# A change to a kernel

A Trainium2 kernel in raw Bass. Each change is traced through the code before it is run; then its result is given, and at the end why.

## The inputs

From the reference program:

~~~python
kernel_name = 'mk_audio_tower_d1_tok_aud1d768_r4_21a514'
~~~

The reference program's inputs, by name, type and shape:

~~~text
x: float32 [64, 4000]
L0_tok_conv_w0: float32 [128, 1, 10]
L0_tok_ln_g0: float32 [128]
L0_tok_ln_b0: float32 [128]
L0_tok_conv_w1: float32 [128, 128, 3]
L0_tok_ln_g1: float32 [128]
L0_tok_ln_b1: float32 [128]
L0_tok_conv_w2: float32 [128, 128, 3]
L0_tok_ln_g2: float32 [128]
L0_tok_ln_b2: float32 [128]
L0_tok_conv_w3: float32 [128, 128, 3]
L0_tok_ln_g3: float32 [128]
L0_tok_ln_b3: float32 [128]
L0_tok_conv_w4: float32 [128, 128, 3]
L0_tok_ln_g4: float32 [128]
L0_tok_ln_b4: float32 [128]
L0_tok_conv_w5: float32 [128, 128, 2]
L0_tok_ln_g5: float32 [128]
L0_tok_ln_b5: float32 [128]
L0_tok_conv_w6: float32 [128, 128, 2]
L0_tok_ln_g6: float32 [128]
L0_tok_ln_b6: float32 [128]
L0_tok_fln_g: float32 [128]
L0_tok_fln_b: float32 [128]
L0_tok_proj_w: float32 [128, 192]
L0_tok_proj_b: float32 [192]
L0_attn_w_qkv: float32 [576, 192]
L0_attn_w_proj: float32 [192, 192]
L0_attn_b_proj: float32 [192]
L0_ffn_router_w: float32 [192, 8]
L0_ffn_w_gate: float32 [8, 192, 192]
L0_ffn_w_up: float32 [8, 192, 192]
L0_ffn_w_down: float32 [8, 192, 192]
L0_ffn_ws_gate: float32 [192, 768]
L0_ffn_ws_up: float32 [192, 768]
L0_ffn_ws_down: float32 [768, 192]
L0_ffn_sg_w: float32 [192, 1]
L0_ffn_sg_b: float32 [1]
~~~

## The kernel

This version passes the check below. Parts that the changes do not touch are left out, as marked.

~~~python
from contextlib import ExitStack
from math import sqrt
import numpy as np
import concourse.bass as bass
from concourse import mybir
ALU = mybir.AluOpType
ACT = mybir.ActivationFunctionType
F32 = mybir.dt.float32
BF16 = mybir.dt.bfloat16
F32R = mybir.dt.float32r
I32 = mybir.dt.int32
U32 = mybir.dt.uint32
AX = mybir.AxisListType
P = 128
# ... lines 15 to 20 left out
ROUND = 2 * GROUP
# ... lines 22 to 27 left out
PARTS = 3
class Layer:
    def __init__(self, n, taps, pos, row, per_chunk, chunks, first_tap):
        self.n, self.taps, self.pos, self.row = n, taps, pos, row
        self.per_chunk = per_chunk
        self.chunks = chunks
        self.cols = per_chunk * pos
        self.w = self.cols // 4
        self.first_tap = first_tap
# ... lines 37 to 44 left out
TOK = BATCH * L6.pos
TT = TOK // P
SEQ = L6.pos
D, HEADS, DH = 192, 12, 16
KD = D // 96
LANDMARKS = 64
# ... lines 51 to 57 stand in the diff
        self.eng, self.sem, self.base, self.n = eng, sem, 0, 0
    def done(self, ins):
        ins.then_inc(self.sem, 1)
        self.n += 1
    def settle(self):
        self.eng.wait_ge(self.sem, self.base + self.n)
    def at(self, base):
# ... lines 65 to 71 left out
        steps.done(nc.vector.scalar_tensor_tensor(out=u, in0=t, scalar=-0.5, in1=y, op0=ALU.mult, op1=ALU.mult))
        steps.settle()
        steps.done(nc.vector.scalar_tensor_tensor(out=y, in0=u, scalar=1.5, in1=y, op0=ALU.add, op1=ALU.mult))
# ... lines 75 to 86 left out
    rows = lambda l, s: step("rows", l, s)
# ... lines 88 to 94 left out
    def first(batch):
        return step("first", 0, batch // GROUP, batch % GROUP)
# ... lines 97 to 172 left out
    out, bank, held = [], 0, None
# ... lines 174 to 193 left out
    def __init__(self, rounds, per):
        self.pair = AHEAD + per["pair"] * rounds
        self.conv, self.sets = per["conv"] * rounds, per["norm"] * rounds
        self.scale, self.gelu = per["scale"] * rounds, per["gelu"] * rounds
# ... lines 198 to 201 left out
def conv_tower(nc, io, res, top):
    body, per = round_plan(False)
    last, _ = round_plan(True)
    sem = lambda n: top.enter_context(nc.semaphore(n))
# ... lines 206 to 223 left out
    scaled = sem("scaled")
# ... lines 225 to 227 left out
    ident, h6, lnp = res["ident"], res["h6"], res["lnp"]
    with ExitStack() as ctx:
        sb = lambda n, s, d=F32: ctx.enter_context(nc.sbuf_tensor(n, s, d))
        ps = ctx.enter_context(nc.psum_tensor("ps", [P, 8, 512], F32))
        ypair = [ps[:, 0:2, :], ps[:, 2:4, :]]
        spread = [ps[:, 4, :], ps[:, 5, :]]
# ... lines 234 to 264 left out
        rows = sb("rows", [96, 2, 400], BF16)
# ... lines 266 to 292 left out
        def batch_taken(plan, r, o, batch, of=0):
# ... lines 294 to 320 left out
        with nc.Block() as block:
# ... lines 322 to 405 left out
                def first(b, bank):
                    for h in range(2):
                        mm = pe.matmul(ypair[bank][:, h, 0:400], w0_stack[:, :],
                                       win[:, b * POS0 + h * 400:b * POS0 + h * 400 + 400], start=True, stop=True)
                    mm.then_inc(y_ready, 1)
# ... lines 411 to 475 left out
            def _(act):
                act.wait_ge(w_in, 48)
                def first(s, p, b, pair):
                    act.wait_ge(y_ready, pair + 1)
                    act.activation(h0[:, s, p, 0:POS0].rearrange("p (h t) -> p h t", h=2), ypair[b][:, :, 0:400],
                                   ACT.Gelu, scale=lnp[:, 0:1], bias=lnp[:, 1:2]).then_inc(y_taken, 1)
# ... lines 482 to 485 left out
                def run(plan, r, o):
                    for what, l, s, p, n in plan:
                        L = LAYERS.get(l)
# ... lines 489 to 508 left out
            def _(dve):
# ... lines 510 to 580 left out
                def run(plan, r, o):
                    for what, l, s, p, n in plan:
                        L = LAYERS.get(l)
# ... lines 584 to 615 left out
                            nc.vector.tensor_tensor(h, h, spread[n["scale"] % 2][:, 0:L.cols].rearrange(
                                "p (b t) -> p b t", t=L.pos), ALU.mult).then_inc(scaled, 1)
# ... lines 618 to 620 left out
                with dve.Fori(1, ROUNDS - 1) as r:
                    steps.at(start + each * r)
                    run(body, r, Origin(r, per))
                    assert steps.n == each
# ... lines 625 to 635 stand in the diff
        at, out = 0, {}
        for i in rows:
            out[i] = slice(at, at + self.width(i))
            at += self.width(i)
        return out, at
    def by_term(self, buffers, i):
        batch = next(n for n, rows in enumerate(self.batches) if i in rows)
        places, wide = self.places(self.batches[batch])
        full = buffers[batch][:, 0:self.terms * wide].rearrange("p (k n) -> p k n", k=self.terms)[:, :, places[i]]
# ... lines 645 to 660 stand in the diff
    def after(self, *jobs, times=1):
        add = lambda f: sum(f(j) for j in jobs)
        return Before(self.jobs + len(jobs) * times, self.sums + add(lambda j: len(j.batches)) * times, self.reduced + add(lambda j: len(j.reduced)) * times,
                      self.copied + add(lambda j: j.copied()) * times, self.pooled + add(lambda j: j.pooled) * times)
# ... lines 665 to 684 left out
def attention(nc, io, res, top):
    sem = lambda n: top.enter_context(nc.semaphore(n))
# ... lines 687 to 692 left out
    qkv_copied = [sem("qkv_copied0"), sem("qkv_copied1")]
    scores_ready = sem("scores_ready")
    exp_done = sem("exp_done")
    peaks = sem("peaks")
    eye_ready = sem("eye_ready")
# ... lines 698 to 700 left out
    row_done = sem("row_done")
    copied = sem("copied")
    cubic_ready = sem("cubic_ready")
    share_ready = sem("share_ready")
# ... lines 705 to 710 stand in the diff
    ident, h6, lnp, hidden = (res[k] for k in ("ident", "h6", "lnp", "hidden"))
    pick_ready = sem("pick_ready")
    pick_copied = res["pick_copied"] = sem("pick_copied")
    with ExitStack() as ctx:
        sb = lambda n, s, d=F32: ctx.enter_context(nc.sbuf_tensor(n, s, d))
        pick_f = sb("pick_f", [EXPERTS + 1, PICK_TILES, P])
        pt = ctx.enter_context(nc.psum_tensor("pt", [P, 4, 1024], F32))
        proj_w, qkv_w, out_w, proj_b, out_b = (res[k] for k in ("proj_w", "qkv_w", "out_w", "proj_b", "out_b"))
# ... lines 719 to 722 left out
        rowt = sb("rowt", [P, 2, HL * R * DH])
        for_pe = sb("for_pe", [P, 3 * HL * R * DH])
# ... lines 725 to 740 stand in the diff
        warm = sb("a_warm", [P, 1])
# ... lines 742 to 768 stand in the diff
                    pt[odd * BATCH:(odd + 1) * BATCH, 2 + t % 2, half * 512:half * 512 + 3 * HL * DH])
        def heads_turned(positions, half):
# ... lines 771 to 773 left out
        def pooled_row(job, i):
            at = job.places(job.by_pool)[0][i].start * job.terms
            size = job.width(i) * job.terms
            return from_pool[:, at:at + size].rearrange("p (a b k) -> p a b k", a=job.first(i).shape[1], k=job.terms)
        with nc.Block() as block:
            @block.tensor
            def _(pe):
# ... lines 781 to 796 left out
                for t in range(TT):
                    for n in range(2):
                        if t >= 2:
                            pe.wait_ge(qkv_copied[n], 2 * (t - 1))
                        for k in range(KD):
                            mm = pe.matmul(pt[:, 2 + t % 2, n * 512:n * 512 + 288], xhat_t[:, k, t * P:(t + 1) * P],
                                           qkv_w[:, k, n * 288:(n + 1) * 288], start=(k == 0), stop=(k == KD - 1))
                    mm.then_inc(qkv_ready, 1)
                def sums(job, at):
# ... lines 806 to 820 stand in the diff
                    sums(closing, at_iteration(n).after(squaring))
                sums(applying, at_applying)
                pe.wait_ge(out_lanes, 1)
                for i in range(SEQ):
                    at = i % (SEQ // 2) * P
                    mm = pe.transpose(pt[0:96, i // (SEQ // 2), at:at + P], attn[:, i, :], ident[:, :])
# ... lines 827 to 829 left out
                for t in range(TT):
                    for k in range(KD):
                        mm = pe.matmul(pt[:, 2 + t // 4, (t % 4 // 2) * 512 + (t % 2) * D:(t % 4 // 2) * 512 + (t % 2) * D + D],
# ... lines 833 to 835 left out
            def _(pool):
                pool.memset(eye[:, :, :], 0.0).then_inc(eye_ready, 1)
                pool.wait_ge(eye_ready, 1)
                pool.affine_select(out=eye[:, :, :], in_=eye[:, :, :], compare_op=ALU.not_equal, fill=1.0, base=0,
                                   pattern=[[1, R], [-1, R]], channel_multiplier=0).then_inc(eye_ready, 1)
# ... lines 841 to 846 stand in the diff
                starts = [[P, PICK_TILES], [1, P]]
# ... lines 848 to 852 left out
                def multiply(job, at):
# ... lines 854 to 856 left out
                    for i in job.sum_pe_pool:
                        pool.tensor_tensor(job.by_term(sum_buffers, i), job.first(i), job.second(i),
                                           ALU.mult).then_inc(pool_multiplied, 1)
                    for i in job.by_pool:
                        pool.tensor_tensor(pooled_row(job, i), job.first(i), job.second(i), ALU.mult).then_inc(pool_multiplied, 1)
# ... lines 862 to 869 stand in the diff
                with pool.Fori(0, PINV_ITERS) as n:
                    multiply(squaring, at_iteration(n))
# ... lines 872 to 875 left out
            def _(act):
# ... lines 877 to 885 left out
                def copies(job, at):
                    def mirror(rows):
                        for i in rows:
                            if i in job.mirrors():
                                act.wait_ge(row_done, at.reduced + job.reduced.index(i) + 1)
# ... lines 891 to 918 stand in the diff
                    act.copy(*heads_turned(0, half)).then_inc(heads_ready, 1)
            @block.vector
            def _(dve):
# ... lines 922 to 942 left out
                nc.vector.tensor_copy(xhat_t[:, :, :].rearrange("p k (i b) -> p k b i", i=SEQ),
# ... lines 944 to 960 stand in the diff
                            settled = steps.base + steps.n
                        if m >= 1:
                            dve.wait_ge(a_steps, settled - (m < n))
                            nc.vector.tensor_reduce(job.out(job.by_vector[m - 1]), ready, AX.X, ALU.add).then_inc(row_done, 1)
                        ready = products
                    for m, i in enumerate(job.by_pool):
                        dve.wait_ge(pool_multiplied, at.pooled + len(job.sum_pe_pool) + m + 1)
                        nc.vector.tensor_reduce(job.out(i), pooled_row(job, i), AX.X, ALU.add).then_inc(row_done, 1)
                    dve.wait_ge(row_done, at.reduced + len(job.reduced))
                    dve.wait_ge(copied, at.copied + job.copied())
                for t in range(TT):
                    dve.wait_ge(qkv_ready, t + 1)
                    for odd in range(2):
# ... lines 974 to 980 stand in the diff
                steps.settle()
                square = [P, HL, SEQ, SEQ]
# ... lines 983 to 991 left out
                steps.done(nc.vector.reciprocal(flat(rden), flat(den)))
                steps.settle()
# ... lines 994 to 1002 stand in the diff
                steps.settle()
                steps.done(nc.vector.scalar_tensor_tensor(out=den[:, :, :], in0=smat[:, :, 1:R, 0], scalar=ROOT, in1=den[:, :, :],
# ... lines 1005 to 1009 left out
                steps.done(nc.vector.tensor_reduce(scale[:, 0:1], padsum[:, :], AX.X, ALU.max))
                steps.settle()
# ... lines 1012 to 1025 stand in the diff
                    out=heads(e1), in0=heads(e2), scalar=scale[:, 1:2],
                    in1=eye[:, :, :].rearrange("p i j -> p (i j)").unsqueeze(1).broadcast_to([P, HL, R * R]),
                    op0=ALU.mult, op1=ALU.add).then_inc(e_ready, 1)
                dve.wait_ge(e_ready, 1)
                start = steps.n
# ... lines 1031 to 1045 stand in the diff
                dve.wait_ge(turned, 4)
                steps.done(nc.vector.tensor_copy(*heads_turned(1, 0)))
# ... lines 1048 to 1053 left out
def experts(nc, io, res, top):
    sem = lambda n: top.enter_context(nc.semaphore(n))
# ... lines 1056 to 1064 left out
    iota_ready = sem("iota_ready")
# ... lines 1066 to 1068 left out
    silu_done = sem("silu_done")
    act_ready = sem("act_ready")
# ... lines 1071 to 1074 left out
    scaled = sem("f_scaled")
    act_hi = sem("act_hi")
    act_lo = sem("act_lo")
    down_in = sem("down_in")
    down_hi = sem("down_hi")
    down_lo = sem("down_lo")
    down_done = sem("down_done")
    cross_done = sem("cross_done")
    out_ready = sem("out_ready")
# ... lines 1084 to 1086 left out
    N_HID = EXPERTS * HID + SHID
    MT = N_HID // P
    ROUTED_T = EXPERTS * HID // P
    NE = EXPERTS + 1
    HALF = TOK // 2
    REST = D - P
    ident, ident_b, hidden, pick = (res[k] for k in ("ident", "ident_b", "hidden", "expert_pick"))
    gate_w, up_w, router_w, gate_b = (res[k] for k in ("gate_w", "up_w", "router_w", "gate_b"))
    with ExitStack() as ctx:
        sb = lambda n, s, d=F32: ctx.enter_context(nc.sbuf_tensor(n, s, d))
        pf = ctx.enter_context(nc.psum_tensor("pf", [P, 4, 1024], F32))
# ... lines 1098 to 1100 left out
        SPLIT = 4
        w_hi = sb("w_hi", [P, SPLIT, 2, 3, P], F32R)
# ... lines 1103 to 1116 stand in the diff
        acts = sb("acts", [P, MT, TOK])
        HIGH = 3
        high, low = sb("acts_hi", [P, HIGH, TOK], F32R), sb("acts_lo", [P, HIGH, TOK], F32R)
        w_both = sb("down_both", [P, MT, 2, D], F32R)
        w_high, w_low = w_both[:, :, 0, :], w_both[:, :, 1, :]
# ... lines 1122 to 1131 left out
        in_use = lambda v: halves(v)[:, :, 0:HALF]
        raw = pf[:, 1, 896:896 + TT * NE]
# ... lines 1134 to 1140 stand in the diff
            @block.sync
            def _(sp):
# ... lines 1143 to 1146 left out
                sp.wait_ge(out_done, 16 * TT)
            @block.gpsimd
# ... lines 1149 to 1154 stand in the diff
                    for g in range(2):
                        pool.wait_ge(hi_ready, 2 * m + g + 1)
                        rounded, left_over = w_hi[:, m % SPLIT, g, :, :], w_lo[:, m % LOWS, g, :, :]
# ... lines 1158 to 1166 stand in the diff
                    pool.wait_ge(cross_done, t + 1)
                    pool.tensor_tensor(hidden[:, t, :], hidden[:, t, :], cross[:, t, :], ALU.add).then_inc(summed, 1)
            def spread_tile(pe, tile):
                for n in range(2):
                    mm = pe.matmul(spread[:, n * 512:n * 512 + HALF], pick[:, tile, :], mix_t[:, n * HALF:(n + 1) * HALF],
# ... lines 1172 to 1174 left out
            def _(pe):
                pe.wait_ge(f_pe, 1)
                pe.wait_ge(res["pick_copied"], 4)
                for j, a in reversed(X_TILES):
                    for t in range(TT):
                        mm = pe.transpose(pf[:, j, t * P:(t + 1) * P], xhat[:, t, a:a + P], ident[:, :])
# ... lines 1181 to 1186 stand in the diff
                        for t in range(TT):
                            tokens = slice(t * P, (t + 1) * P)
                            pe.matmul(raw[:, t * NE:(t + 1) * NE], xt[:, 0, tokens], router_w[:, 0, :], start=True, stop=False)
                            mm = pe.matmul(raw[:, t * NE:(t + 1) * NE], xt[0:REST, 1, tokens], router_w[0:REST, 1, :],
# ... lines 1191 to 1194 left out
                    if m == MT - 2:
                        pe.wait_ge(mix_parts, 3)
                        for t in range(TT):
                            mm = pe.matmul(up_out(m)[0:PICK_ROWS, t * P:(t + 1) * P], parts[:, t, :], ident_b[:, :], start=True, stop=True)
                        mm.then_inc(mix_turned, 1)
                    pe.wait_ge(lo_ready, 2 * (m + 1))
                    for g, out in enumerate((gate_out(m), up_out(m))):
                        if g == 1 and m == 1:
                            pe.wait_ge(logits_ready, 1)
                        if g == 1 and m == MT - 2:
# ... lines 1205 to 1211 stand in the diff
                                               start=(j == 0), stop=(j == len(products) - 1))
                        if g == 0 and m == MT - 1:
                            pe.wait_ge(silu_done, MT - 1)
                            spread_tile(pe, 0)
# ... lines 1216 to 1241 stand in the diff
                    for g in range(2):
                        act.copy(w_hi[:, m % SPLIT, g, :, :], whole(m, g)).then_inc(hi_ready, 1)
                act.wait_ge(res["f_in"], 16 * res["f_loads"])
# ... lines 1245 to 1247 left out
                act.copy(x[1][:, :], pf[:, 1, 0:TOK]).then_inc(x_high, 1)
                act.wait_ge(f_turned, 3)
                act.copy(x[0][:, :], pf[:, 0, 0:TOK]).then_inc(x_high, 1)
                act.copy(xt[:, 0, :], pf[:, 0, 0:TOK]).then_inc(xt_ready, 1)
# ... lines 1252 to 1258 stand in the diff
                    act.activation(halves(silu[m % 2][:, :]), in_use(gate_out(m)), ACT.Silu).then_inc(silu_done, 1)
                    if m + SPLIT - 1 < MT:
                        rounded(m + SPLIT - 1)
                    if DOWN_FIRST <= m < DOWN_FIRST + DOWN_STEPS:
# ... lines 1263 to 1273 stand in the diff
            @block.vector
            def _(dve):
                steps = Steps(dve, f_steps)
                over = lambda v, n=8: v.unsqueeze(2).broadcast_to([P, TT, n])
                def gated(m):
                    dve.wait_ge(silu_done, m + 1)
# ... lines 1280 to 1286 stand in the diff
                def remainder(m):
                    dve.wait_ge(act_hi, m + 1)
                    nc.vector.tensor_tensor(low[:, m % HIGH, :], full(m), high[:, m % HIGH, :].bitcast(F32), ALU.subtract).then_inc(act_lo, 1)
# ... lines 1290 to 1319 left out
                gated(1)
# ... lines 1321 to 1327 stand in the diff
                steps.done(nc.vector.reciprocal(peak[:, :], total[:, :]))
# ... lines 1329 to 1355 left out
                dve.wait_ge(mix_turned, 1)
# ... lines 1357 to 1367 stand in the diff
                    nc.vector.tensor_tensor(hidden[:, t, :], hidden[:, t, :], sums_of(t)[:, 0:D], ALU.add).then_inc(main_added, 1)
def shared_tensors(nc, ctx):
    sb = lambda n, s, d=F32: ctx.enter_context(nc.sbuf_tensor(n, s, d))
    return {"ident": sb("ident", [P, P]), "ident_b": sb("ident_b", [P, P], BF16),
# ... lines 1372 to 1374 left out
            "attention_in": ctx.enter_context(nc.semaphore("attention_in"))}
# ... lines 1376 to 1381 left out
    sb = lambda n, s, d=F32: ctx.enter_context(nc.sbuf_tensor(n, s, d))
    N = EXPERTS * HID + SHID
    res.update(hidden=sb("hidden", [P, TT, D]), proj_b=sb("proj_b", [P, D]), out_b=sb("out_b", [P, D]),
               gate_w=sb("gate_w", [P, 3, N]), up_w=sb("up_w", [P, 3, N]),
               router_w=sb("router_w", [P, 2, EXPERTS + 1]), gate_b=sb("gate_b", [P, 1]),
               f_in=ctx.enter_context(nc.semaphore("experts_in")), f_loads=5)
# ... lines 1388 to 1399 left out
        res = shared_tensors(nc, top)
# ... lines 1401 to 1404 left out
def kernel(**a):
# ... lines 1406 to 1430 left out
    for name, x in arrays.items():
        x = np.ascontiguousarray(x)
        sent[f"in_{name}"] = x
        io[name] = nc.dram_tensor(f"in_{name}", x.shape, mybir.dt.from_np(x.dtype), kind="ExternalInput").ap()
    io["out"] = nc.dram_tensor("out_tokens", (TOK, D), F32, kind="ExternalOutput").ap()
# ... lines 1436 to 1438 left out
~~~

## The check

Each version is built for the chip and then run in the instruction-level simulator with its race detector on. The run must end, and the outputs must be finite and agree with the reference within bounds. A version can fail by a data race, a semaphore race, a deadlock, NaN or inf, wrong values, a read of memory that it has not written, or a refusal by the build. The simulator fills memory that was never written with NaN and refuses most reads of bytes that still belong to an earlier tile.

## Change 1, to the kernel above

~~~diff
--- before.py
+++ after.py
@@ -51,7 +51,7 @@
 PADS = LANDMARKS - SEQ
 PINV_ITERS = 6
 EXPERTS, HID, SHID = 8, 192, 768
-PICK_ROWS = 2 * 32 + EXPERTS + 1
+PICK_ROWS = P
 PICK_TILES = EXPERTS * HID // P + 1
 class Steps:
     def __init__(self, eng, sem):
@@ -625,11 +625,11 @@
                 steps.at(start + each * (ROUNDS - 1))
                 run(last, ROUNDS - 1, Origin(ROUNDS - 1, per))
 class RowSums:
-    def __init__(self, terms, width, sum_pe, sum_pe_pool, by_vector, by_pool, first, second, out, mirror=None):
-        self.batches = [sum_pe + sum_pe_pool] if mirror else [sum_pe, sum_pe_pool]
-        self.terms, self.width = terms, width
+    def __init__(self, terms, width, sum_pe, sum_pe_pool, by_vector, by_pool, near, first, second, out, bank=0, mirror=None):
+        self.batches = [rows for rows in (sum_pe, sum_pe_pool) if rows]
+        self.terms, self.width, self.bank = terms, width, bank
         self.sum_pe, self.sum_pe_pool, self.by_vector, self.by_pool = sum_pe, sum_pe_pool, by_vector, by_pool
-        self.first, self.second, self.out, self.mirror = first, second, out, mirror
+        self.near, self.first, self.second, self.out, self.mirror = near, first, second, out, mirror
         self.reduced = by_vector + by_pool
         self.pooled = len(sum_pe_pool) + len(by_pool)
     def places(self, rows):
@@ -645,16 +645,20 @@
         return full.rearrange("p k (a b) -> p a b k", a=self.first(i).shape[1])
     def copies(self, bank, rows):
         places, wide = self.places(rows)
+        if self.mirror:
+            last = len(rows)
+            both = bank[:, 0:wide].rearrange("p (i h j) -> p i h j", i=last, h=self.first(0).shape[1])
+            whole, below = self.mirror(None)
+            yield whole, both.rearrange("p i h j -> p h i j")
+            yield below, both[:, :, :, last:].rearrange("p i h j -> p h i j")
+            return
         for i in rows:
-            src = bank[:, places[i]].rearrange("p (a b) -> p a b", a=self.first(i).shape[1])
-            yield self.out(i), src
-            if self.mirror and self.mirror(i) is not None:
-                yield self.mirror(i)[0], src[:, :, 1:]
+            yield self.out(i), bank[:, places[i]].rearrange("p (a b) -> p a b", a=self.first(i).shape[1])
     def mirrors(self):
         return [i for i in self.reduced if self.mirror and self.mirror(i) is not None]
     def copied(self):
         batch = list(self.sum_pe) + list(self.sum_pe_pool)
-        return len(batch) + (sum(self.mirror(i) is not None for i in batch) if self.mirror else 0) + len(self.mirrors())
+        return (2 if self.mirror else len(batch)) + len(self.mirrors())
 class Before:
     def __init__(self, jobs=0, sums=0, reduced=0, copied=0, pooled=0):
         self.jobs, self.sums, self.reduced, self.copied, self.pooled = jobs, sums, reduced, copied, pooled
@@ -705,6 +709,11 @@
     e_ready = sem("e_ready")
     out_lanes = sem("out_lanes")
     heads_ready = sem("heads_ready")
+    near_ready = sem("near_ready")
+    smat_ready = sem("smat_ready")
+    norm_rows = sem("norm_rows")
+    norm_ready = sem("norm_ready")
+    scale_spread = sem("scale_spread")
     R = SEQ + 1
     HL = HEADS // 2
     ROOT = sqrt(PADS)
@@ -725,16 +734,17 @@
         norm6 = for_pe[:, 0:TOK].rearrange("p (t c) -> p t c", t=TT)
         norm6t = for_pe[:, TOK:2 * TOK]
         xhat = for_pe[:, 2 * TOK:2 * TOK + TT * D].rearrange("p (t c) -> p t c", t=TT)
-        pool_for_pe = sb("pool_for_pe", [P, 3 * HL * R * DH])
+        pool_for_pe = sb("pool_for_pe", [P, 2 * HL * R * DH])
         sum_buffers = [for_pe, pool_for_pe]
-        from_pool = sb("from_pool", [P, 2 * HL * R * DH])
+        from_pool = sb("from_pool", [P, 4 * HL * R * DH])
         scores = sb("scores", [P, HL, SEQ, SEQ])
         peak, epad, den, rden = (sb(n, [P, HL, SEQ]) for n in ("peak", "epad", "den", "rden"))
         smat = sb("smat", [P, HL, R, R])
         e1, e2, c4 = (sb(n, [P, HL, R, R]) for n in ("e1", "e2", "c4"))
         e34 = sb("e34", [P, HL, R, R])
         eye = sb("eye", [P, R, R])
-        norms, all_norms, scale = sb("norms", [P, 2]), sb("all_norms", [P, 2]), sb("scale", [P, 2])
+        norms, scale = sb("norms", [P, 2]), sb("scale", [P, 2])
+        ones, top_norms = sb("ones_row", [1, P]), sb("top_norms", [1, 3])
         padsum = sb("padsum", [P, HL])
         wv = sb("wv", [P, HL, R, DH])
         attn = sb("attn", [P, SEQ, HL * DH])
@@ -742,27 +752,51 @@
         q_l, k_l, v_l = (lanes[:, :, a, :] for a in range(3))
         LOADS = 5
         grid = lambda x: x.rearrange("p (h d) -> p h d", d=DH)
-        scoring = RowSums(DH, lambda i: HL * SEQ, [0, 1, 2], [3, 4, 5], [6, 7, 8, 9], [10, 11],
+        def near_rows(starts, per, wide, view):
+            return lambda i: view(starts[i // per][:, i % per * wide:i % per * wide + wide])
+        bank = lambda n, half=0: pt[:, n, half * 512:half * 512 + 512]
+        lane_row = lambda x: x.rearrange("p (h d) -> p h d", d=DH)
+        mat_row = lambda x: x.rearrange("p (h k) -> p h k", k=R)
+        q_near = near_rows([bank(3, 0), bank(3, 1)], 3, HL * DH, lane_row)
+        s_near = near_rows([bank(2, 0), bank(2, 1)], 4, HL * R, mat_row)
+        e_near = near_rows([bank(3, 0), bank(3, 1)], 3, HL * R, mat_row)
+        scoring = RowSums(DH, lambda i: HL * SEQ, [0, 1], [6, 7], [2, 3, 4, 5], [8, 9, 10, 11],
+                          lambda i: q_near(i).unsqueeze(2).broadcast_to([P, HL, SEQ, DH]),
                           lambda i: grid(q_l[:, i, :]).unsqueeze(2).broadcast_to([P, HL, SEQ, DH]),
                           lambda i: k_l.rearrange("p j (h d) -> p h j d", d=DH), lambda i: scores[:, :, i, :])
-        valuing = RowSums(SEQ, lambda i: HL * DH, [0, 1, 2], [3, 4, 5], [6, 7, 8, 9, 10], [11, 12],
+        valuing = RowSums(SEQ, lambda i: HL * DH, [0, 1, 2], [7, 8], [3, 4, 5, 6], [9, 10, 11, 12],
+                          lambda i: s_near(i)[:, :, 1:R].unsqueeze(2).broadcast_to([P, HL, DH, SEQ]),
                           lambda i: smat[:, :, i, 1:R].unsqueeze(2).broadcast_to([P, HL, DH, SEQ]),
                           lambda i: v_l.rearrange("p j (h d) -> p h d j", d=DH), lambda i: wv[:, :, i, :])
-        applying = RowSums(R, lambda i: HL * DH, [0, 1, 2], [3, 4, 5], [6, 7, 8, 9], [10, 11],
+        applying = RowSums(R, lambda i: HL * DH, [0, 1, 2], [6, 7], [3, 4, 5], [8, 9, 10, 11],
+                           lambda i: e_near(i).unsqueeze(2).broadcast_to([P, HL, DH, R]),
                            lambda i: e1[:, :, i + 1, :].unsqueeze(2).broadcast_to([P, HL, DH, R]),
-                           lambda i: wv[:, :, :, :].rearrange("p h k d -> p h d k"), lambda i: grid(attn[:, i, :]))
-        def product(a, b, out):
-            return RowSums(R, lambda i: HL * (R - i), [0, 1], [3], [4, 5, 6], [2, 7, 8, 9, 10, 11, 12],
-                           lambda i: a[:, :, i, :].unsqueeze(2).broadcast_to([P, HL, R - i, R]),
-                           lambda i: b[:, :, i:R, :], lambda i: out[:, :, i, i:R],
-                           lambda i: (out[:, :, i + 1:R, i], out[:, :, i, i + 1:R]) if i < R - 1 else None)
-        outer, squaring, closing = product(smat, smat, e2), product(e1, e1, e2), product(e2, c4, e1)
+                           lambda i: wv[:, :, :, :].rearrange("p h k d -> p h d k"),
+                           lambda i: grid(attn[:, i, :]))
+        FULL = 2
+        sum_near = [near_rows([bank(n)], FULL, HL * R, mat_row) for n in range(2)]
+        late_near = [near_rows([bank(2, n)], FULL, HL * R, mat_row) for n in range(2)]
+        def product(a, b, out, n, near):
+            def mirror(i):
+                if i is None:
+                    return out[:, :, 0:FULL, :], out[:, :, FULL:R, 0:FULL].rearrange("p h j i -> p h i j")
+                return (out[:, :, i + 1:R, i], out[:, :, i, i + 1:R]) if i < R - 1 else None
+            first = lambda i: 0 if i < FULL else i
+            spread = lambda x, i: x.unsqueeze(2).broadcast_to([P, HL, R - first(i), R])
+            return RowSums(R, lambda i: HL * (R - first(i)), [0, 1], [], [2, 3], [4, 5, 6, 7, 8, 9, 10, 11, 12],
+                           lambda i: spread(near(i), i), lambda i: spread(a[:, :, i, :], i),
+                           lambda i: b[:, :, first(i):R, :], lambda i: out[:, :, i, first(i):R], n, mirror)
+        after_sums = lambda n: lambda i: sum_near[1 - n](i) if i < FULL else late_near[n](i - FULL)
+        outer = product(smat, smat, e2, 0, s_near)
+        squaring = product(e1, e1, e2, 0, after_sums(0))
+        closing = product(e2, c4, e1, 1, after_sums(1))
         at_scoring = Before()
         at_valuing = at_scoring.after(scoring)
         at_outer = at_valuing.after(valuing)
         at_first = at_outer.after(outer)
         at_iteration = lambda n: at_first.after(squaring, closing, times=n)
         at_applying = at_iteration(PINV_ITERS)
+        NEAR0 = 5
         lined = lambda x: x[:, :, :, :].rearrange("p h i j -> p (h i j)")
         def to_lanes(t, odd, half):
             return (lanes[half * BATCH:(half + 1) * BATCH, 2 * t + odd, :, :].rearrange("p a c -> p (a c)"),
@@ -806,15 +840,22 @@
                     for n, rows in enumerate(job.batches):
                         if n == 0:
                             pe.wait_ge(multiplied, at.jobs + 1)
-                        if n == len(job.batches) - 1:
+                        if n == 1:
                             pe.wait_ge(pool_multiplied, at.pooled + len(job.sum_pe_pool))
                         wide = job.places(rows)[1]
                         for k in range(job.terms):
-                            mm = pe.matmul(pt[:, n, 0:wide], ident[:, :], sum_buffers[n][:, k * wide:(k + 1) * wide],
+                            mm = pe.matmul(pt[:, job.bank + n, 0:wide], ident[:, :], sum_buffers[n][:, k * wide:(k + 1) * wide],
                                            start=(k == 0), stop=(k == job.terms - 1))
                         mm.then_inc(pe_summed, 1)
                 sums(scoring, at_scoring)
+                pe.wait_ge(peaks, 2)
+                for n in range(2):
+                    mm = pe.matmul(pt[0:1, 3, n * P:(n + 1) * P], norms[:, n:n + 1], ident[:, :], start=True, stop=True)
+                mm.then_inc(norm_rows, 1)
                 sums(valuing, at_valuing)
+                pe.wait_ge(norm_ready, 1)
+                pe.wait_ge(eye_ready, 5)
+                pe.matmul(pt[:, 3, 512:513], ones[:, :], top_norms[:, 2:3], start=True, stop=True).then_inc(scale_spread, 1)
                 sums(outer, at_outer)
                 with pe.Fori(0, PINV_ITERS) as n:
                     sums(squaring, at_iteration(n))
@@ -841,6 +882,7 @@
                 pool.memset(smat[:, :, 0, :], ROOT / LANDMARKS).then_inc(eye_ready, 1)
                 pool.wait_ge(eye_ready, 3)
                 pool.memset(smat[:, :, 0, 0], PADS / LANDMARKS).then_inc(eye_ready, 1)
+                pool.memset(ones[:, :], 1.0).then_inc(eye_ready, 1)
                 pool.memset(res["expert_pick"][:, :, :], 0.0).then_inc(pick_ready, 1)
                 pool.memset(pick_f[:, :, :], 1.0).then_inc(pick_ready, 1)
                 pool.wait_ge(pick_ready, 2)
@@ -862,8 +904,7 @@
                 for half in range(2):
                     pool.wait_ge(qkv_copied[half], 2 * TT)
                 multiply(scoring, at_scoring)
-                pool.wait_ge(peaks, 2)
-                pool.partition_all_reduce(all_norms[:, :], norms[:, :], P, bass.bass_isa.ReduceOp.max).then_inc(peaks, 1)
+                pool.wait_ge(smat_ready, 1)
                 multiply(valuing, at_valuing)
                 multiply(outer, at_outer)
                 pool.wait_ge(e_ready, 1)
@@ -891,28 +932,45 @@
                                 act.copy(*job.mirror(i)).then_inc(copied, 1)
                     def batch(n, rows):
                         act.wait_ge(pe_summed, at.sums + n + 1)
-                        for to, src in job.copies(pt[:, n, :], rows):
+                        for to, src in job.copies(pt[:, job.bank + n, :], rows):
                             act.copy(to, src).then_inc(copied, 1)
-                    mirror(job.by_vector[:2])
-                    if len(job.batches) == 2:
-                        batch(0, job.sum_pe)
-                    mirror(job.by_vector[2:])
-                    mirror(job.by_pool[:-3])
-                    batch(len(job.batches) - 1, job.batches[-1])
-                    mirror(job.by_pool[-3:])
+                    mirror(job.by_vector)
+                    mirror(job.by_pool[:-4])
+                    for n, rows in enumerate(job.batches):
+                        batch(n, rows)
+                    mirror(job.by_pool[-4:])
+                def bring(banks, rows, count, src):
+                    for m, to in enumerate(banks):
+                        n = min(rows, count - m * rows)
+                        act.copy(to[:, 0:n * HL * src.shape[3]].rearrange("p (r h k) -> p r h k", r=n, h=HL),
+                                 src[:, :, m * rows:m * rows + n, :].rearrange("p h r k -> p r h k")).then_inc(near_ready, 1)
+                def bring_rows(n, x, at):
+                    act.wait_ge(row_done, at.reduced)
+                    act.wait_ge(copied, at.copied)
+                    bring([bank(2, n)], FULL, FULL, x[:, :, FULL:2 * FULL, :])
+                act.wait_ge(qkv_copied[0], 2 * TT)
+                act.wait_ge(qkv_copied[1], 2 * TT)
+                bring([bank(3, 0), bank(3, 1)], 3, 6, q_l.rearrange("p r (h k) -> p h r k", k=DH))
                 copies(scoring, at_scoring)
                 act.wait_ge(scores_ready, 1)
                 act.activation(scores[:, :, :, :], scores[:, :, :, :], ACT.Exp, scale=DH ** -0.5).then_inc(exp_done, 1)
                 act.activation(epad[:, :, :], peak[:, :, :], ACT.Exp, scale=-(DH ** -0.5)).then_inc(exp_done, 1)
+                act.wait_ge(smat_ready, 1)
+                act.wait_ge(eye_ready, 4)
+                bring([bank(2, 0), bank(2, 1)], 4, 7, smat)
                 copies(valuing, at_valuing)
                 copies(outer, at_outer)
                 act.wait_ge(e_ready, 1)
+                bring([bank(1)], FULL, FULL, e1)
                 with act.Fori(0, PINV_ITERS) as n:
-                    act.wait_ge(row_done, at_iteration(n).reduced)
-                    act.wait_ge(copied, at_iteration(n).copied)
+                    bring_rows(0, e1, at_iteration(n))
                     act.activation(lined(e34), lined(e1), ACT.Copy, scale=0.75).then_inc(share_ready, 1)
                     copies(squaring, at_iteration(n))
+                    bring_rows(1, e2, at_iteration(n).after(squaring))
                     copies(closing, at_iteration(n).after(squaring))
+                act.wait_ge(row_done, at_applying.reduced)
+                act.wait_ge(copied, at_applying.copied)
+                bring([bank(3, 0), bank(3, 1)], 3, 6, e1[:, :, 1:R, :])
                 copies(applying, at_applying)
                 act.wait_ge(turned, 4)
                 for half in range(2):
@@ -944,17 +1002,20 @@
                                       pt[0:96, 0:2, 0:TOK].rearrange("p k (b i) -> p k b i", i=SEQ)).then_inc(to_pe, 1)
                 steps.done(nc.vector.tensor_tensor(hidden[:, :, :], hidden[:, :, :], out_b[:, :].unsqueeze(1)
                                                    .broadcast_to([P, TT, D]), ALU.add))
-                def sums(job, at):
+                def sums(job, at, near, late_near=None):
+                    dve.wait_ge(near_ready, near)
                     for i in job.sum_pe:
-                        ins = nc.vector.tensor_tensor(job.by_term(sum_buffers, i), job.first(i), job.second(i), ALU.mult)
+                        ins = nc.vector.tensor_tensor(job.by_term(sum_buffers, i), job.near(i), job.second(i), ALU.mult)
                     ins.then_inc(multiplied, 1)
+                    if late_near is not None:
+                        dve.wait_ge(near_ready, late_near)
                     n = len(job.by_vector)
                     for m in range(n + 1):
                         if m < n:
                             i = job.by_vector[m]
                             if m >= 2:
                                 dve.wait_ge(row_done, at.reduced + m - 1)
-                            row = job.first(i), job.second(i)
+                            row = job.near(i), job.second(i)
                             products = rowt[:, m % 2, 0:job.width(i) * job.terms].rearrange(
                                 "p (a b k) -> p a b k", a=row[0].shape[1], k=job.terms)
                             steps.done(nc.vector.tensor_tensor(products, *row, ALU.mult))
@@ -974,7 +1035,7 @@
                         nc.vector.tensor_copy(*to_lanes(t, odd, 1)).then_inc(qkv_copied[1], 1)
                 for half in range(2):
                     dve.wait_ge(qkv_copied[half], 2 * TT)
-                sums(scoring, at_scoring)
+                sums(scoring, at_scoring, 2)
                 steps.done(nc.vector.tensor_reduce(peak[:, :, :], scores[:, :, :, :], AX.X, ALU.max))
                 steps.settle()
                 steps.done(nc.vector.tensor_scalar(peak[:, :, :], peak[:, :, :], 0.0, None, ALU.max))
@@ -994,9 +1055,10 @@
                 dve.wait_ge(eye_ready, 4)
                 real = smat[:, :, 1:R, 1:R]
                 steps.done(nc.vector.tensor_tensor(real, scores[:, :, :, :], rden[:, :, :].unsqueeze(3).broadcast_to(square), ALU.mult))
-                steps.done(nc.vector.scalar_tensor_tensor(out=smat[:, :, 1:R, 0], in0=epad[:, :, :], scalar=ROOT, in1=rden[:, :, :],
-                                                          op0=ALU.mult, op1=ALU.mult))
-                steps.settle()
+                nc.vector.scalar_tensor_tensor(out=smat[:, :, 1:R, 0], in0=epad[:, :, :], scalar=ROOT, in1=rden[:, :, :],
+                                               op0=ALU.mult, op1=ALU.mult).then_inc(smat_ready, 1)
+                steps.settle()
+                dve.wait_ge(smat_ready, 1)
                 steps.done(nc.vector.tensor_reduce(den[:, :, :], real, AX.X, ALU.add))
                 steps.done(nc.vector.tensor_reduce(peak[:, :, :], real.rearrange("p h i j -> p h j i"), AX.X, ALU.add))
                 steps.done(nc.vector.tensor_reduce(padsum[:, :], smat[:, :, 1:R, 0], AX.X, ALU.add))
@@ -1012,14 +1074,18 @@
                 nc.vector.tensor_scalar(norms[:, 0:1], norms[:, 0:1], 1.0, None, ALU.max).then_inc(peaks, 1)
                 nc.vector.tensor_scalar(norms[:, 1:2], norms[:, 1:2], scale[:, 0:1], PADS / LANDMARKS,
                                         ALU.max, ALU.add).then_inc(peaks, 1)
-                sums(valuing, at_valuing)
-                sums(outer, at_outer)
-                dve.wait_ge(peaks, 3)
-                steps.done(nc.vector.tensor_tensor(scale[:, 0:1], all_norms[:, 0:1], all_norms[:, 1:2], ALU.mult))
-                steps.settle()
-                steps.done(nc.vector.reciprocal(scale[:, 1:2], scale[:, 0:1]))
-                steps.settle()
-                steps.done(nc.vector.tensor_scalar(scale[:, 1:2], scale[:, 1:2], -1.0, None, ALU.mult))
+                sums(valuing, at_valuing, 4)
+                dve.wait_ge(norm_rows, 1)
+                steps.done(nc.vector.tensor_reduce(top_norms[:, 0:2], pt[0:1, 3, 0:2 * P].rearrange("p (n c) -> p n c", n=2), AX.X, ALU.max))
+                steps.settle()
+                steps.done(nc.vector.tensor_tensor(top_norms[:, 0:1], top_norms[:, 0:1], top_norms[:, 1:2], ALU.mult))
+                steps.settle()
+                steps.done(nc.vector.reciprocal(top_norms[:, 1:2], top_norms[:, 0:1]))
+                steps.settle()
+                nc.vector.tensor_scalar(top_norms[:, 2:3], top_norms[:, 1:2], -1.0, None, ALU.mult).then_inc(norm_ready, 1)
+                sums(outer, at_outer, 4)
+                dve.wait_ge(scale_spread, 1)
+                steps.done(nc.vector.tensor_copy(scale[:, 1:2], pt[:, 3, 512:513]))
                 steps.settle()
                 heads = lambda x: x[:, :, :, :].rearrange("p h i j -> p h (i j)")
                 nc.vector.scalar_tensor_tensor(
@@ -1031,15 +1097,15 @@
                 each = len(squaring.by_vector) + len(closing.by_vector)
                 with dve.Fori(0, PINV_ITERS) as n:
                     steps.at(start + each * n)
-                    sums(squaring, at_iteration(n))
+                    sums(squaring, at_iteration(n), NEAR0 + 2 * n, NEAR0 + 2 * n + 1)
                     dve.wait_ge(share_ready, n + 1)
                     nc.vector.scalar_tensor_tensor(out=lined(c4), in0=lined(e2), scalar=0.25, in1=lined(e34),
                                                    op0=ALU.mult, op1=ALU.add).then_inc(cubic_ready, 1)
                     dve.wait_ge(cubic_ready, n + 1)
-                    sums(closing, at_iteration(n).after(squaring))
+                    sums(closing, at_iteration(n).after(squaring), NEAR0 + 2 * n + 1, NEAR0 + 2 * n + 2)
                     assert steps.n == each
                 steps.at(start + each * PINV_ITERS)
-                sums(applying, at_applying)
+                sums(applying, at_applying, NEAR0 + 2 * PINV_ITERS + 2)
                 nc.vector.tensor_tensor(attn[:, :, :].rearrange("p i (h d) -> p i h d", d=DH),
                                         wv[:, :, 1:R, :].rearrange("p h i d -> p i h d"),
                                         attn[:, :, :].rearrange("p i (h d) -> p i h d", d=DH), ALU.subtract).then_inc(out_lanes, 1)
@@ -1103,14 +1169,14 @@
         LOWS = 3
         w_lo = sb("w_lo", [P, LOWS, 2, 2, P], F32R)
         whole = lambda m, g: (gate_w, up_w)[g][:, :, m * P:(m + 1) * P]
-        logit, prob = sb("logit", [P, TT, NE]), sb("prob", [P, TT, NE])
+        logit, prob, left = (res["out_b"][:, n * TT * NE:(n + 1) * TT * NE].rearrange("p (t e) -> p t e", t=TT) for n in range(3))
         top = sb("top", [P, TT, 8])
         where = sb("where", [P, TT, 8], U32)
         wheref = sb("wheref", [P, TT, 8])
         iota_i, iota_f = sb("iota_i", [P, 8], I32), sb("iota_f", [P, 8])
         one, two = sb("one", [P, TT, 8]), sb("two", [P, TT, 8])
         peak, total = sb("f_peak", [P, TT]), sb("f_total", [P, TT])
-        mix, left = sb("mix", [P, TT, NE]), sb("mix_left", [P, TT, NE])
+        mix = sb("mix", [P, TT, NE])
         parts = sb("mix_parts_b", [P, TT, PICK_ROWS], BF16)
         mix_t = sb("mix_t", [PICK_ROWS, TOK], BF16)
         silu = [sb("silu", [P, TOK]), res["h6"]]
@@ -1134,7 +1200,7 @@
         spread = pf[:, 2, :]
         sums_of = lambda t: (pf[:, 3, :], pf[:, 0, :], pf[:, 1, :])[t // 2][:, t % 2 * 512:t % 2 * 512 + 2 * D]
         full = lambda m: acts[:, m, :]
-        DOWN_FIRST, DOWN_STEPS = 5, 6
+        DOWN_FIRST, DOWN_STEPS = 3, 6
         DOWN_EACH = MT // DOWN_STEPS
         down_part = lambda n: slice(n * DOWN_EACH, (n + 1) * DOWN_EACH)
         with nc.Block() as block:
@@ -1149,6 +1215,8 @@
             def _(pool):
                 pool.iota(iota_i[:, :], pattern=[[1, 8]], base=0, channel_multiplier=0).then_inc(iota_ready, 1)
                 pool.memset(parts[:, :, :], 0.0).then_inc(iota_ready, 1)
+                pool.memset(w_lo[:, :, :, 1, :].bitcast(F32), 0.0).then_inc(iota_ready, 1)
+                pool.wait_ge(iota_ready, 3)
                 for m in range(MT):
                     if m >= LOWS:
                         pool.wait_ge(up_ready, m - LOWS + 1)
@@ -1158,9 +1226,10 @@
                         pool.tensor_tensor(left_over[:, 0, :], whole(m, g)[:, 0, :], rounded[:, 0, :].bitcast(F32), ALU.subtract)
                         pool.tensor_tensor(left_over[0:REST, 1, :], whole(m, g)[0:REST, 1, :], rounded[0:REST, 1, :].bitcast(F32),
                                            ALU.subtract).then_inc(lo_ready, 1)
-                    if DOWN_FIRST <= m < DOWN_FIRST + DOWN_STEPS:
-                        tiles = down_part(m - DOWN_FIRST)
-                        pool.wait_ge(down_hi, m - DOWN_FIRST + 1)
+                    if DOWN_FIRST + SPLIT - 1 <= m < DOWN_FIRST + SPLIT - 1 + DOWN_STEPS:
+                        n = m - DOWN_FIRST - SPLIT + 1
+                        tiles = down_part(n)
+                        pool.wait_ge(down_hi, n + 1)
                         pool.tensor_tensor(w_low[:, tiles, :], down_w[:, tiles, :], w_high[:, tiles, :].bitcast(F32),
                                            ALU.subtract).then_inc(down_lo, 1)
                 for t in range(TT):
@@ -1181,6 +1250,7 @@
                     mm.then_inc(f_turned, 1)
                 pe.wait_ge(x_high, 2)
                 pe.wait_ge(x_ready, 2)
+                pe.wait_ge(iota_ready, 3)
                 for m in range(MT):
                     if m == 1:
                         pe.wait_ge(xt_ready, 2)
@@ -1205,7 +1275,7 @@
                             pe.wait_ge(mix_copied, 1)
                         hi, lo = w_hi[:, m % SPLIT, g, :, :], w_lo[:, m % LOWS, g, :, :]
                         products = [(hi[:, 0, :], x[0]), (hi[:, 1, :], x[1]), (hi[:, 2, :], x[2]), (lo[:, 0, :], x[0]),
-                                    (lo[0:REST, 1, :], x[1][0:REST, :])]
+                                    (lo[:, 1, :], x[1])]
                         for n in range(2):
                             for j, (w, moving) in enumerate(products):
                                 mm = pe.matmul(out[:, n * 512:n * 512 + HALF], w, moving[:, n * HALF:(n + 1) * HALF],
@@ -1216,26 +1286,30 @@
                     mm.then_inc(up_ready, 1)
                 pe.wait_ge(scaled, 1)
                 spread_tile(pe, 1)
-                pe.wait_ge(act_ready, MT)
                 pe.wait_ge(down_lo, DOWN_STEPS)
-                for m in range(MT):
-                    if 2 <= m + 2 <= ROUTED_T:
+                def spread_after(m):
+                    if m + 2 <= ROUTED_T:
                         pe.wait_ge(scaled, m + 2)
                         spread_tile(pe, m + 2)
+                for m in range(MT):
+                    if m > 0:
+                        spread_after(m)
                     pe.wait_ge(act_lo, m + 1)
-                    stationary = lambda v, t: v[:, t * P:(t + 1) * P]
                     hi, lo = high[:, m % HIGH, :], low[:, m % HIGH, :]
+                    for t in range(TT):
+                        if m == 0 and t == 2:
+                            pe.wait_ge(silu_done, MT)
+                        if m == 0 and t == 4:
+                            pe.wait_ge(act_ready, MT)
+                        out, tokens = sums_of(t), slice(t * P, (t + 1) * P)
+                        pe.matmul(out, hi[:, tokens], w_both[:, m, :, :].rearrange("p a n -> p (a n)"), start=(m == 0), stop=False)
+                        mm = pe.matmul(out[:, 0:D], lo[:, tokens], w_high[:, m, :], start=False, stop=(m == MT - 1))
+                        if m == MT - 1:
+                            mm.then_inc(out_ready, 1)
                     if m < MT - 1:
-                        for t in range(TT):
-                            out = sums_of(t)
-                            pe.matmul(out, stationary(hi, t), w_both[:, m, :, :].rearrange("p a n -> p (a n)"), start=(m == 0), stop=False)
-                            mm = pe.matmul(out[:, 0:D], stationary(lo, t), w_high[:, m, :], start=False, stop=False)
                         mm.then_inc(down_done, 1)
-                    else:
-                        for t in range(TT):
-                            out = sums_of(t)
-                            pe.matmul(out, stationary(hi, t), w_both[:, m, :, :].rearrange("p a n -> p (a n)"), start=False, stop=False)
-                            pe.matmul(out[:, 0:D], stationary(lo, t), w_high[:, m, :], start=False, stop=True).then_inc(out_ready, 1)
+                    if m == 0:
+                        spread_after(m)
             @block.scalar
             def _(act):
                 def rounded(m):
@@ -1252,7 +1326,14 @@
                 act.copy(xt[0:REST, 1, :], pf[0:REST, 1, 0:TOK]).then_inc(xt_ready, 1)
                 act.wait_ge(logits_ready, 1)
                 act.activation(prob[:, :, :], logit[:, :, :], ACT.Exp).then_inc(f_exp, 1)
+                def round_acts(m):
+                    act.wait_ge(scaled, m + 1)
+                    if m >= HIGH:
+                        act.wait_ge(down_done, m - HIGH + 1)
+                    act.copy(high[:, m % HIGH, :], full(m)).then_inc(act_hi, 1)
                 for m in range(MT):
+                    if m == MT - 1:
+                        round_acts(0)
                     act.wait_ge(up_ready, m + 1)
                     if m >= 2:
                         act.wait_ge(act_ready, m - 1)
@@ -1263,11 +1344,8 @@
                         tiles = down_part(m - DOWN_FIRST)
                         act.wait_ge(down_in, 16)
                         act.copy(w_high[:, tiles, :], down_w[:, tiles, :]).then_inc(down_hi, 1)
-                for m in range(MT):
-                    act.wait_ge(scaled, m + 1)
-                    if m >= HIGH:
-                        act.wait_ge(down_done, m - HIGH + 1)
-                    act.copy(high[:, m % HIGH, :], full(m)).then_inc(act_hi, 1)
+                for m in range(1, MT):
+                    round_acts(m)
                 for t in range(TT):
                     act.wait_ge(main_added, t + 1)
                     act.copy(cross[:, t, :], sums_of(t)[:, D:2 * D]).then_inc(cross_done, 1)
@@ -1280,7 +1358,7 @@
                     if m == DOWN_AT:
                         dve.wait_ge(down_lo, DOWN_STEPS)
                     nc.vector.tensor_tensor(halves(full(m)), halves(silu[m % 2][:, :]), in_use(up_out(m)), ALU.mult).then_inc(act_ready, 1)
-                def shared_out(m):
+                def weighted(m):
                     dve.wait_ge(act_ready, m + 1)
                     dve.wait_ge(spread_ready, min(m, ROUTED_T) + 1)
                     nc.vector.tensor_tensor(halves(full(m)), halves(full(m)), in_use(spread), ALU.mult).then_inc(scaled, 1)
@@ -1321,7 +1399,7 @@
                 for t in range(TT):
                     steps.done(nc.vector.max_index(where[:, t, :], top[:, t, :], prob[:, t, 0:EXPERTS]))
                 steps.done(nc.vector.tensor_tensor(total[:, :], top[:, :, 0], top[:, :, 1], ALU.add))
-                dve.wait_ge(iota_ready, 2)
+                dve.wait_ge(iota_ready, 3)
                 steps.done(nc.vector.tensor_copy(iota_f[:, :], iota_i[:, :]))
                 steps.settle()
                 steps.done(nc.vector.tensor_copy(wheref[:, :, :], where[:, :, :]))
@@ -1357,11 +1435,13 @@
                 nc.vector.tensor_copy(mix_t[:, :], up_out(MT - 2)[0:PICK_ROWS, 0:TOK]).then_inc(mix_copied, 1)
                 gated(MT - 3)
                 gated(MT - 2)
-                shared_out(0)
+                weighted(0)
+                remainder(0)
+                weighted(1)
                 gated(MT - 1)
-                remainder(0)
                 for m in range(1, MT):
-                    shared_out(m)
+                    if m + 1 < MT:
+                        weighted(m + 1)
                     remainder(m)
                 for t in range(TT):
                     dve.wait_ge(out_ready, t + 1)
~~~

### Trace

1. Hunks in order:
   - `PICK_ROWS` goes from 73 to 128.
   - `RowSums` gains `near` and `bank`, drops empty batches, and `copies`/`copied()` change for mirrored jobs.
   - Semaphores `near_ready`, `smat_ready`, `norm_rows`, `norm_ready` and `scale_spread` are new.
   - `pool_for_pe` shrinks and `from_pool` grows. `ones` and `top_norms` replace `all_norms`.
   - Row splits change, with near rows in PSUM `pt` banks.
   - PE gets norm matmuls. Pool loses the all-reduce. ACT gets `bring`. DVE `sums` reads near rows.
   - Experts: `logit/prob/left` live in `out_b`, `w_lo` is zeroed, the down rounding moves, and the tail is reordered on PE, ACT and DVE.

2. Sizes. The row lists give SEQ=12 and R=13, with HL=6, DH=16, TOK=768, TT=6.
   - `for_pe` holds 3744: scoring 144·16=2304, valuing 288·12=3456, applying 288·13=3744, products 156·13=2028.
   - `pool_for_pe` holds 2496: 2304, 2304 and 192·13=2496.
   - `from_pool` holds 4992: 4608, 4608, 4992, and products 6·45·13=3510.
   - All fit, the largest exactly. SBUF grows about 5.5 KB; the full total cannot be formed from the printed lines.

3. Do the row lists cover every row, each near row being in PSUM? Scoring on DVE uses rows 0-5, and q is brought 3 rows per bank (288 floats). Valuing uses 0-6, brought 4 and 3 rows (312 floats). Applying uses 0-5, brought 3+3. Outer uses 0-3, inside `s_near`. Pool takes the rest. Each bank slice stays under 512. DVE has one PSUM tensor and one SBUF tensor per instruction, within the Trainium skill's PSUM page.

4. Near counts. Scoring brings 2 (wait 2), smat 2 more (wait 4), e1 into bank (1,0) makes 5. Iteration n: `bring_rows(0)` makes 6+2n and `bring_rows(1)` makes 7+2n. DVE waits 5 then 6 for squaring at n=0, and 6 then 7 for closing; at n=3, 11, 12, 12, 13; at n=5, 15, 16, 16, 17. Applying brings two more: 19 = `NEAR0 + 2*6 + 2`. They agree.

5. Does bank content match `sum_near`? Squaring leaves its two rows in bank 0 as (i h j), 78 floats per row; closing reads `sum_near[0]` with the same stride. Closing leaves e1 rows in bank 1, and the next squaring reads `sum_near[1]`. DVE gets there only after `dve.wait_ge(copied, at.copied + job.copied())`, which follows ACT's wait on `pe_summed`. PE overwrites bank 1 in closing only after `multiplied`, later than squaring's reads.

6. Mirrors. `copies` yields whole [P,6,2,13] and below [P,6,2,11], two increments. `mirrors()` holds rows 2-11, ten increments. `copied()` = 12. ACT issues `by_vector` 2,3, then 4-8, the batch, then 9-12 with row 12 skipped: 10+2. Entry (1,0) is now computed directly; these products commute up to rounding.

7. Could ACT overwrite near rows still in use? `bring_rows(0)` waits `row_done` and `copied` for the prior job, and DVE's bank (2,0) products precede those reductions. `bring_rows(1)` writes bank (2,1), a different 2 KiB bank. At n=0 the `s_near` rows in (2,0) were last read by outer, covered by `at_iteration(0).reduced`. Does e1 change under ACT's read? DVE passes `share_ready`, issued after `bring_rows(0)`, before closing.

8. First bring of q: bank 3 was last used by the qkv output, and ACT waits both `qkv_copied` to 12. The norm matmul overwrites bank (3,0) after `peaks` 2, itself after scoring.

9. Norms. `norms[:, n:n+1]` by `ident` gives [1,128] twice; DVE reduces [1,2,128] after `norm_rows`. Product, reciprocal and negation follow, the first pairs with settles. `ones` [1,128] against [1,1] gives [128,1] at 512 in bank (3,1). PE waits `norm_ready` and `eye_ready` 5: eye, select, smat row, smat corner and ones make five. Cycle? DVE raises `norm_ready` after valuing, whose PE sums precede that wait. None.

10. Pool lost `peaks` 2 and gained `smat_ready`, raised by the second smat write on the in-order DVE. Its valuing rows are 7-12 and outer rows are 4 and up. The smat write no longer counts in `steps`, but `dve.wait_ge(smat_ready, 1)` replaces it. ACT also waits `eye_ready` 4 before bringing row 0. The waits inside `multiply` (854-856) are left out.

11. Loop steps: each product has two `by_vector` rows, so `each`=4 and the assertion holds. `settled` gives waits 1 then 2.

12. `PICK_ROWS`=128: `parts` is memset whole, the pick table too; `mix_t` is copied on all 128 rows. The table's declaration is left out. Extra rows are zero on both sides.

13. `out_b` alias: 3·54=162 of 192 columns; attention read it early on DVE.

14. `lo[:, 1, :]` now uses rows 64-127 of `w_lo`, written by the memset before `iota_ready` 3; later writes touch only `[0:REST]`. PE waits 3. `x[1]` was already read on all rows. The memset writes an F32R tile through an F32 view; zero is exact at any rounding. The Trainium skill does not say that the build objects, so this remains a residual risk.

15. Down rounding: ACT at m=3..8, Pool at 6..11 with n=0..5. Pool m=11 needs `up_ready` 9 and `down_hi` 6, from ACT m=8, needing gated(6). Previously ACT m=10 needed gated(8), so the demand on DVE before `DOWN_AT` drops.

16. Tail. ACT before silu(17) waits `scaled` 1: DVE's weighted(0) needs `spread_ready` 1, from PE m=17 g=0, which needs `silu_done` 17, already raised. remainder(0) needs `act_hi` 1, issued. weighted(1) needs tile 1, after `scaled` 1. gated(17) needs silu(17), now free. weighted(2) needs tile 2, which PE issues after m=0's matmuls, needing `act_lo` 1, `silu_done` 18, `act_ready` 18 and `scaled` 2: all earlier. Middle m=5: weighted(6) needs tile 6, issued at PE m=4 after `scaled` 6-1+1=6, i.e. weighted(5), done. At m=17 no weighted remains.

17. Early down writes go to `pf` 3 before `act_ready` 18. The bank maps are left out, but `spread` (2) waits silu 16, and `raw` in 1 waits at m=1 g=1, consistent with up_out odd in 1. remainder(0) follows gated(16), so any m=16 output is consumed. `pf` 0 waits silu 18 and `pf` 1 waits `act_ready` 18.

18. Buffer reuse by three: `round_acts(3)` waits `down_done` 1; `low` is covered through `act_hi`.

19. No fault was found. The riskiest new access is DVE reading PE's result in banks 0/1 as near rows, closed by the `copied` wait ending `sums`. Residual risks are the F32R memset and the unprinted space total. Forecast: passes.

Verdict before the run: it passes the check (chance of passing: 79 in 100).

### Result

The version passed the check. It also gave the right result on a Trainium2 chip.

## Why change 1 passed

A near version failed with a data race:

~~~text
RaceCondition: Serialization hazard (Pool instruction with Q7 core 4 writing SBUF partitions 64-79 then Pool instruction with Q7 core 0 writing SBUF partitions 64-79): the earlier instruction is Pool instruction #170 and engine Pool is only synchronized with Pool instructions through #168 when the current instruction issues; two Q7 cores both reading, or both writing, the same 16 SBUF partitions at the same time can corrupt data and hang the Pool engine (seen on trn2 hardware). Make the Pool engine wait for the earlier instruction's completion before it issues the current one.
Earlier instruction:
[cut]
~~~

From that version to this one:

~~~diff
--- before.py
+++ after.py
@@ -1216,5 +1216,6 @@
                 pool.iota(iota_i[:, :], pattern=[[1, 8]], base=0, channel_multiplier=0).then_inc(iota_ready, 1)
                 pool.memset(parts[:, :, :], 0.0).then_inc(iota_ready, 1)
-                pool.memset(w_lo[REST:P, :, :, 1, :].bitcast(F32), 0.0).then_inc(iota_ready, 1)
+                pool.memset(w_lo[:, :, :, 1, :].bitcast(F32), 0.0).then_inc(iota_ready, 1)
+                pool.wait_ge(iota_ready, 3)
                 for m in range(MT):
                     if m >= LOWS:
~~~

The place that could break most easily is the new zeroing of `w_lo` on Pool. `REST = D - P` is 64. The near version zeroed `w_lo[REST:P, ...]`, an operand that starts at partition 64. Q7 cores are counted from the operand's start, so core 0 writes partitions 64-79 there. The instruction just before it, `pool.memset(parts[:, :, :], 0.0)`, starts at 0, so its core 4 writes 64-79, and no wait stands between them. The message names core 4 and then core 0 on exactly those partitions; it cuts the names, so `parts` is likely Pool instruction #170. That the bytes differ does not matter: the message's rule is about two cores on the same 16 partitions.

The passing version zeroes `w_lo[:, ...]` from partition 0. The iota, both memsets and the later `left_over` subtractions then start at 0, and each 16-partition group keeps its core. The full memset also covers rows 0-63, which `left_over[0:REST, 1, :]` rewrites. The added `pool.wait_ge(iota_ready, 3)` orders those writes. It comes after the memset, so on its own it would not have removed the reported pair (not run).

In the attention part, the PSUM near rows are guarded by `near_ready` and by the `copied` wait that ends `sums`.

The trace in hindsight. The forecast was right. Step 14 came nearest: it found that rows 64-127 need zeros and that PE waits for them. For ordering it looked only at PE, though, and never asked which Q7 core writes each partition group or mentioned Pool's own wait. That leaves the near version's fault unexamined. Steps 4, 5 and 7 close the main PSUM risks with counts that hold: 19 near increments, 78 floats per row. The result settles two open doubts: the build accepts the memset through the F32 view, and the space fits. Step 17 rested partly on left-out bank maps, step 10 left the waits inside `multiply` open, and step 12 lacked the pick table's declaration.

To carry over. When a Pool instruction is added on a partition slice that does not start where its Pool neighbours start, count the Q7 cores from each operand's start and require a completion wait wherever two cores meet on the same 16 partitions, even for different buffers.
